# A change to a kernel

A Trainium2 kernel in raw Bass. Each change is traced through the code before it is run; then its result is given, and at the end why.

## The inputs

The reference program's inputs, by name, type and shape:

~~~text
L0_attn_a_x: float32 [4, 1024, 256]
L0_attn_a_w_qkv: float32 [256, 768]
L0_attn_a_w_out: float32 [256, 256]
L0_attn_a_ln_scale: float32 [16]
L0_attn_a_ln_bias: float32 [16]
L0_attn_b_delta: float32 [256, 16, 1]
L0_attn_b_alpha: float32 [256, 16, 1]
L0_attn_b_beta: float32 [256, 16, 1]
L0_attn_b_gamma: float32 [256, 16]
L0_ffn_gate_w: float32 [16, 256]
L0_ffn_w1: float32 [16, 352, 256]
L0_ffn_w2: float32 [16, 256, 176]
L0_ffn_shared_w1: float32 [704, 256]
L0_ffn_shared_w2: float32 [256, 352]
~~~

## The kernel

This version passes the check below. Parts that the changes do not touch are left out, as marked.

~~~python
from contextlib import ExitStack
import numpy as np
import concourse.bass as bass
from concourse import mybir
F32 = mybir.dt.float32
F32R = mybir.dt.float32r
BF16 = mybir.dt.bfloat16
ACT = mybir.ActivationFunctionType
ALU = mybir.AluOpType
AX = mybir.AxisListType
P = 128
B, N, E = 4, 1024, 256
H, D = 16, 16
KE = E // P
NT = N // P
G = 4
NG = NT // G
GT = G * P
H2 = 2 * H
PARTS = 6
KP = PARTS * D
EPS = 1e-5
ONE = 1
NX, TOPK, IH, SH = 16, 6, 176, 352
FM = NX * IH // P
FC = FM + -(-SH // P)
VW = 32
Q = 4
RA = 6
LAGS = 4
def attention(nc, x, w_qkv, w_out, ln_affine, rope, ident_in, x1):
    ctx = ExitStack()
    with ctx:
        def sb(name, shape, dt=F32):
            return ctx.enter_context(nc.sbuf_tensor(name, shape, dt))
        def sem(name):
            return ctx.enter_context(nc.semaphore(name))
        psum = ctx.enter_context(nc.psum_tensor("attn_psum", [P, 8, 512], F32))
        ident = sb("a_ident", [P, P])
# ... lines 40 to 45 left out
        wo = sb("wo_sb", [P, KE, E])
        xa = sb("xa", [P, NT, E])
        xr = sb("xr", [P, NT, E])
# ... lines 49 to 54 left out
        xn = sb("xn", [P, NG, G, E])
        xh = sb("xh", [P, NG, KE, GT], F32R)
        xl = sb("xl", [P, NG, KE, GT], F32R)
        work = sb("work", [P, 6, H2, D])
# ... lines 59 to 63 left out
        parts = sb("parts", [P, 3, H2, PARTS, D], BF16)
        qt = sb("qt", [P, H, N], BF16)
        kt = sb("kt", [P, H, N], BF16)
        v = sb("v", [P, NT, H, VW])
        a = sb("a", [P, RA, 2, 512])
        wq_f = a[:].rearrange("p r h n -> p (r h n)")[:, 0:KE * 3 * E].rearrange("p (k n) -> p k n", k=KE)
        rec = sb("rec", [P, 2, G, Q])
        ot = sb("ot", [P, 2, 512])
        at = xn[:].rearrange("p g t e -> p (g t e)").rearrange("p (g k n) -> p g k n", g=NG, k=KE)
        ao = work[:].rearrange("p i h d -> p (i h d)")[:, 0:NT * E].rearrange("p (i e) -> p i e", e=E)
        s_const = sem("s_const")
        s_made = sem("s_made")
        s_wsplit = sem("s_wsplit")
        s_xa = [sem(f"s_xa{g}") for g in range(NG)]
        s_xr = sem("s_xr")
        s_store = sem("s_store")
# ... lines 80 to 103 left out
        s_parts = sem("s_parts")
# ... lines 105 to 112 left out
        s_av = sem("s_av")
        s_rec = sem("s_rec")
        s_nrm = sem("s_nrm")
        s_ot = sem("s_ot")
        s_otT = sem("s_otT")
        s_aoT = sem("s_aoT")
        s_aT = sem("s_aT")
        s_y = sem("s_y")
        s_x1 = sem("s_x1")
# ... lines 122 to 125 left out
        S = lambda n: psum[:, 2 * (n % 3):2 * (n % 3) + 2, :]
        OT = lambda qc: psum[:, 6 + qc, :]
        LOWER = [(0, [(0, 0, range(0, 4))]),
                 (0, [(1, 0, range(1, 4)), (3, 384, range(3, 4))]),
                 (0, [(2, 0, range(2, 4))])]
        UPPER = [(1, [(j, 0, range(4, 8))]) for j in range(4)]
        CORNER = [(1, [(4, 0, range(4, 8))]),
                  (1, [(5, 0, range(5, 8)), (7, 384, range(7, 8))]),
                  (1, [(6, 0, range(6, 8))])]
        ORDER = [0, 2, 3, 1, 4, 8, 5, 9, 6, 7]
        UNITS = [(LOWER + UPPER + CORNER)[i] for i in ORDER]
        NU = len(UNITS)
        WORK = [(quad, u, half) for quad in range(H // Q) for u in range(NU) for half in range(2)]
        NB = len(WORK)
        width = lambda u: sum(len(o) * P for _, _, o in UNITS[u][1])
        diagonal = lambda u: UNITS[u][1][0][0] == UNITS[u][1][0][2][0]
        NDIAG = [sum(diagonal(u) for _, u, _ in WORK[:n]) for n in range(NB + 1)]
        LAST = [max(u for u in range(NU) if UNITS[u][0] == qc) for qc in range(2)]
        DONE = [n for n, (quad, u, half) in enumerate(WORK) if half and u in LAST]
        NQ = 2 * (H // Q)
        STEPS = NT + 6
        def batches(engine, batch):
            with engine.Fori(0, B - 1) as b:
                batch(b, True)
            batch(B - 1, False)
        block = ctx.enter_context(nc.Block())
        @block.sync
        def _(sp):
            sp.sem_inc(s_store, ONE)
            for g in range(NG):
                sp.dma_start(xa[:, G * g:G * g + G, :], x[0, G * g:G * g + G, :, :].rearrange("t p e -> p t e")).then_inc(s_xa[g], 16)
            sp.dma_start(wq_f, w_qkv).then_inc(s_const, 16)
            sp.dma_start(ident[:], ident_in).then_inc(s_const, 16)
            sp.dma_start(wo[:], w_out).then_inc(s_const, 16)
            sp.dma_start(rope_sb[:], rope).then_inc(s_const, 16)
            sp.dma_start(affine[:], ln_affine.partition_broadcast(P)).then_inc(s_const, 16)
            def load_rows(b):
                for g in range(NG):
                    sp.dma_start(xa[:, G * g:G * g + G, :],
                                 x[bass.ds(b, 1), G * g:G * g + G, :, :].rearrange("o t p e -> p (o t) e")
                                 ).then_inc(s_xa[g], 16)
            def batch(b, more):
                if more:
                    sp.wait_ge(s_xn, ONE + NT * b + NT)
                    load_rows(b + 1)
                sp.wait_ge(s_store, ONE + 16 * b)
                sp.dma_start(xr[:], x[bass.ds(b, 1), :, :, :].rearrange("o t p e -> p (o t) e")).then_inc(s_xr, 16)
                sp.wait_ge(s_x1, ONE + 2 * NG * b + 2 * NG)
                sp.dma_start(x1[bass.ds(b, 1), :, :, :].rearrange("o t p e -> p (o t) e"), xr[:]).then_inc(s_store, 16)
            batches(sp, batch)
            sp.wait_ge(s_store, ONE + 16 * B)
        @block.gpsimd
        def _(pool):
            pool.memset(v[:, :, :, D + 1:], 0.0)
            pool.memset(v[:, :, :, D:D + 1], 1.0).then_inc(s_made, 1)
            pool.memset(neg_half[:], -0.5).then_inc(s_made, 1)
            pool.memset(eps[:], EPS).then_inc(s_made, 1)
            pool.memset(head_eps[:], EPS).then_inc(s_made, 1)
            pool.wait_ge(s_const, 80)
            pool.wait_ge(s_made, 4)
            def token_rstd(b, g):
                n = NG * b + g
                pool.wait_ge(s_stat, n + 1)
                r = rstd[:, G * g:G * g + G]
                pool.tensor_tensor(r, mv[:, G * g:G * g + G, 1], eps[:], ALU.add).then_inc(s_eps, 1)
                pool.wait_ge(s_eps, n + 1)
                pool.tensor_tensor(r, r, neg_half[:, 0:G], ALU.pow).then_inc(s_rstd, 1)
            def batch(b, more):
                for s in range(STEPS):
                    if 0 <= (i := s - 3) < NT:
                        pool.wait_ge(s_w, NT * b + i + 1)
                        w = work[:, i % 6]
                        pool.tensor_tensor(w, w, affine[:, 0:1, :].to_broadcast([P, H2, D]), ALU.mult).then_inc(s_sc, 1)
                        pool.wait_ge(s_sc, NT * b + i + 1)
                        pool.tensor_tensor(w, w, affine[:, 1:2, :].to_broadcast([P, H2, D]), ALU.add).then_inc(s_wb, 1)
                    if (i := s) < NT:
                        pool.wait_ge(s_d1, NT * b + i + 1)
                        w = work[:, i % 6]
                        pool.tensor_tensor(w, w, t2[:, i % 2], ALU.add).then_inc(s_add, 1)
                for n, (quad, u, half) in enumerate(WORK):
                    if not diagonal(u):
                        continue
                    pool.wait_ge(s_q1, NB * b + n + 1)
                    two = len(UNITS[u][1])
                    d = a[:, n % RA].rearrange("p h (o q) -> p h o q", q=P)[:, :, 0:3 * two - 2:3, :]
                    pool.tensor_tensor(d, d, d, ALU.mult).then_inc(s_ad1, 1)
                    pool.wait_ge(s_ad1, NDIAG[NB] * b + NDIAG[n] + 1)
                    pool.sem_inc(s_passed, 1)
                    for k in range(two):
                        last = pool.affine_select(out=d[:, :, k], in_=d[:, :, k], compare_op=ALU.is_ge, fill=0.0,
                                                  base=0, pattern=[[0, 2], [1, P]], channel_multiplier=-1)
                    last.then_inc(s_ad, 1)
                if more:
                    for g in range(NG):
                        token_rstd(b + 1, g)
            for g in range(NG):
                token_rstd(0, g)
            batches(pool, batch)
        @block.scalar
        def _(act):
            act.sem_inc(s_v, ONE)
            act.sem_inc(s_ev, ONE)
            act.wait_ge(s_const, 80)
            act.activation(ident_bf[:], ident[:], ACT.Copy).then_inc(s_wsplit, 1)
            act.activation(wq_h[:], wq_f, ACT.Copy).then_inc(s_wsplit, 1)
            act.wait_ge(s_made, 4)
            def batch(b, more):
                for s in range(STEPS):
                    if s % G == 0 and s < NT:
                        g = s // G
                        for k in range(KE):
                            act.wait_ge(s_xT, 4 * b + 2 * g + k + 1)
                            act.activation(xh[:, g, k, :], psT(k), ACT.Copy).then_inc(s_xh, 1)
                    if (i := s) < NT:
                        act.wait_ge(s_qkv, NT * b + i + 1)
                        act.activation(v[:, i, :, 0:D], psV.rearrange("p (h d) -> p h d", d=D), ACT.Copy).then_inc(s_v, 1)
                    if 0 <= (i := s - 6) < NT:
                        for c in range(4):
                            act.wait_ge(s_tr, 4 * NT * b + 4 * i + c + 1)
                            to = (qt, kt)[c // 2]
                            act.activation(to[0:KP, 8 * (c % 2):8 * (c % 2) + 8, i * P:(i + 1) * P], psTr(c),
                                           ACT.Copy).then_inc(s_ev, 1)
                    if 0 <= (i := s - 2) < NT:
                        act.wait_ge(s_var, NT * b + i + 1)
                        act.activation(hr[:, i], var[:, i], ACT.Sqrt, bias=head_eps[:], scale=1.0 / D).then_inc(s_sd, 1)
                    if 0 <= (i := s - 4) < NT:
                        act.wait_ge(s_r1, NT * b + i + 1)
                        act.activation(parts[:, i % 3, :, 1, :], work[:, i % 6], ACT.Copy).then_inc(s_h2, 1)
                    if 0 <= (i := s - 3) < NT:
                        act.wait_ge(s_wb, NT * b + i + 1)
                        act.activation(parts[:, i % 3, :, 0, :], work[:, i % 6], ACT.Copy).then_inc(s_h1, 1)
                    if 0 <= (i := s - 1) < NT:
                        act.wait_ge(s_u, NT * b + i + 1)
                        if i >= 2:
                            act.wait_ge(s_var, NT * b + i - 1)
                        act.activation(sq[:, i % 2], work[:, i % 6], ACT.Square).then_inc(s_sq, 1)
                def keep_output(m):
                    act.wait_ge(s_av, ONE + NB // 2 * b + (DONE[m] + 1) // 2)
                    act.activation(ot[:, m % 2, :], OT(m % 2), ACT.Copy).then_inc(s_ot, 1)
                m = 0
                for n, (quad, u, half) in enumerate(WORK):
                    act.wait_ge(s_s, NB * b + n + 1)
                    act.wait_ge(s_av, ONE + NB // 2 * b + max(0, (n - RA) // 2 + 1))
                    w = width(u)
                    act.activation(a[:, n % RA, :, 0:w], S(n)[:, :, 0:w], ACT.Square).then_inc(s_q1, 1)
                    if n - 3 in DONE:
                        keep_output(m)
                        m += 1
                keep_output(m)
                for g in range(NG):
                    for k in range(KE):
                        act.wait_ge(s_aoT, 4 * b + 2 * g + k + 1)
                        act.activation(at[:, g, k, :], psum[:, 2 * g + k, :], ACT.Copy).then_inc(s_aT, 1)
            batches(act, batch)
        @block.vector
        def _(dve):
            for free in (s_xn, s_xl, s_nrm, s_x1):
                dve.sem_inc(free, ONE)
            dve.wait_ge(s_wsplit, 2)
            dve.tensor_tensor(wq_l[:], wq_f, wq_h[:].bitcast(F32), ALU.subtract).then_inc(s_wsplit, 1)
            def normalise(b, g):
                n = NG * b + g
                dve.wait_ge(s_xa[g], 16 * b + 16)
                for t in range(G * g, G * g + G):
                    dve.bn_stats(stats[:, t, :], xa[:, t, :]).then_inc(s_st, 1)
                dve.wait_ge(s_st, NT * b + G * g + G)
                dve.memset(pad[:], 0.0)
                for t in range(G * g, G * g + G):
                    last = dve.bn_aggr(mv[:, t, :], stats[:, t, :])
                last.then_inc(s_stat, 1)
            def normalise2(b, g):
                dve.wait_ge(s_rstd, NG * b + g + 1)
                for t in range(G):
                    i = G * g + t
                    dve.tensor_scalar(xn[:, g, t, :], xa[:, i, :], mv[:, i, 0:1], rstd[:, i:i + 1],
                                      ALU.subtract, ALU.mult).then_inc(s_xn, 1)
            def batch(b, more):
                for s in range(STEPS):
                    if s % G == 0 and s < NT:
                        g = s // G
                        for k in range(KE):
                            dve.wait_ge(s_xh, 4 * b + 2 * g + k + 1)
                            dve.tensor_tensor(xl[:, g, k, :], psT(k), xh[:, g, k, :].bitcast(F32),
                                              ALU.subtract).then_inc(s_xl, 1)
                    if 0 <= (i := s - 3) < NT:
                        w = work[:, i % 6]
                        dve.wait_ge(s_sd, NT * b + i + 1)
                        dve.reciprocal(hr[:, i], hr[:, i]).then_inc(s_r, 1)
                        dve.wait_ge(s_r, NT * b + i + 1)
                        dve.tensor_tensor(w, w, hr[:, i].unsqueeze(2).to_broadcast([P, H2, D]), ALU.mult).then_inc(s_w, 1)
                    if 0 <= (i := s - 4) < NT:
                        w = work[:, i % 6]
                        dve.wait_ge(s_h1, NT * b + i + 1)
                        dve.tensor_tensor(w, w, parts[:, i % 3, :, 0, :], ALU.subtract).then_inc(s_r1, 1)
                    if (i := s) < NT:
                        dve.wait_ge(s_qkv, NT * b + i + 1)
# ... lines 322 to 333 left out
                    if 0 <= (i := s - 5) < NT:
# ... lines 335 to 342 left out
                        dve.tensor_copy(k[:, :, 5, :], k[:, :, 0, :])
                        dve.tensor_copy(k[:, :, 2, :], k[:, :, 1, :]).then_inc(s_parts, 1)
                    if 0 <= (i := s - 1) < NT:
                        w = work[:, i % 6]
                        dve.wait_ge(s_add, NT * b + i + 1)
                        dve.reduce_sum(mean[:, i], w, AX.X).then_inc(s_m, 1)
                        dve.wait_ge(s_m, NT * b + i + 1)
                        dve.scalar_tensor_tensor(out=w, in0=mean[:, i].unsqueeze(2).to_broadcast([P, H2, D]),
                                                 scalar=-1.0 / D, in1=w, op0=ALU.mult, op1=ALU.add).then_inc(s_u, 1)
                def norm(m):
                    quad, qc = m // 2, m % 2
                    dve.wait_ge(s_otT, NQ * b + m + 1)
                    o = OT(qc).rearrange("p (i h d) -> p i h d", h=Q, d=VW)
                    r = rec[:, qc]
                    dve.reciprocal(r, o[:, :, :, D]).then_inc(s_rec, 1)
                    dve.wait_ge(s_rec, NQ * b + m + 1)
                    to = ao[:, G * qc:G * qc + G, Q * D * quad:Q * D * quad + Q * D].rearrange("p i (h d) -> p i h d", d=D)
                    dve.tensor_tensor(to, o[:, :, :, 0:D], r.unsqueeze(3).to_broadcast([P, G, Q, D]),
                                      ALU.mult).then_inc(s_nrm, 1)
                m = 0
                for n, (quad, u, half) in enumerate(WORK):
                    lo = P if diagonal(u) else 0
                    hi = UNITS[u][1][1][1] if len(UNITS[u][1]) > 1 else width(u)
                    dve.wait_ge(s_q1, NB * b + n + 1)
                    t = a[:, n % RA, :, lo:hi]
                    dve.tensor_tensor(t, t, t, ALU.mult).then_inc(s_a, 1)
                    if n - 6 in DONE:
                        norm(m)
                        m += 1
                if more:
                    normalise(b + 1, 0)
                norm(m)
                if more:
                    normalise(b + 1, 1)
                dve.wait_ge(s_xr, 16 * b + 16)
                for g in range(NG):
                    for c in range(2):
                        dve.wait_ge(s_y, 4 * b + 2 * g + c + 1)
                        t = xr[:, G * g + 2 * c:G * g + 2 * c + 2, :]
                        dve.tensor_tensor(t, t, psum[:, 4 + 2 * g + c, :].rearrange("p (t e) -> p t e", e=E),
                                          ALU.add).then_inc(s_x1, 1)
                    if more:
                        normalise2(b + 1, g)
            for g in range(NG):
                normalise(0, g)
            for g in range(NG):
                normalise2(0, g)
            batches(dve, batch)
        @block.tensor
        def _(pe):
            pe.sem_inc(s_av, ONE)
            pe.wait_ge(s_wsplit, 3)
            def project(i, g, t):
                for out, lo, hi in ((psum[:, 2 + i % 2, :], 0, 2 * E), (psV, 2 * E, 3 * E)):
                    n = 0
                    for xs, ws in ((xh, wq_h), (xh, wq_l), (xl, wq_h)):
                        for k in range(KE):
                            last = pe.matmul(out, xs[:, g, k, t * P:(t + 1) * P], ws[:, k, lo:hi],
                                             start=n == 0, stop=n == 3 * KE - 1)
                            n += 1
                last.then_inc(s_qkv, 1)
            def batch(b, more):
                for s in range(STEPS):
                    if s % G == 0 and s < NT:
                        g = s // G
                        pe.wait_ge(s_xn, ONE + NT * b + G * g + G)
                        pe.wait_ge(s_xl, ONE + 4 * b + 2 * g)
                        for k in range(KE):
                            for t in range(G):
                                last = pe.transpose(psT(k)[:, t * P:(t + 1) * P], xn[:, g, t, k * P:(k + 1) * P], ident[:])
                            last.then_inc(s_xT, 1)
                        pe.wait_ge(s_xl, ONE + 4 * b + 2 * g + 2)
                    if (i := s) < NT:
                        if i >= 2:
                            pe.wait_ge(s_d1, NT * b + i - 1)
                        pe.wait_ge(s_v, ONE + NT * b + i)
                        if i == 0:
                            pe.wait_ge(s_x1, ONE + 4 * b)
                        project(i, i // G, i % G)
                    if 0 <= (i := s - 6) < NT:
                        pe.wait_ge(s_parts, NT * b + i + 1)
                        for c in range(4):
                            if i or c:
                                pe.wait_ge(s_ev, ONE + 4 * NT * b + 4 * i + c - 1)
                            for h in range(8):
                                last = pe.transpose(psTr(c)[:, h, :], parts[:, i % 3, 8 * c + h], ident_bf[:])
                            last.then_inc(s_tr, 1)
                pe.wait_ge(s_ev, ONE + 4 * NT * b + 4 * NT)
                pe.wait_ge(s_v, ONE + NT * b + NT)
                def scores(n):
                    quad, u, half = WORK[n]
                    if n >= 3:
                        pe.wait_ge(s_q1, NB * b + n - 2)
                    for hh in range(2):
                        h = Q * quad + 2 * half + hh
                        for j, col, tiles in UNITS[u][1]:
                            w = len(tiles) * P
                            last = pe.matmul(S(n)[:, hh, col:col + w], kt[0:KP, h, j * P:(j + 1) * P],
                                             qt[0:KP, h, tiles[0] * P:tiles[0] * P + w], start=True, stop=True)
                    last.then_inc(s_s, 1)
                def values(n):
                    quad, u, _ = WORK[n]
                    qc = UNITS[u][0]
                    pe.wait_ge(s_a, NB * b + n + 1)
                    if diagonal(u):
                        pe.wait_ge(s_ad, NDIAG[NB] * b + NDIAG[n + 1])
                    if UNITS[u][1][0][0] == 0:
                        pe.wait_ge(s_nrm, ONE + NQ * b + max(0, 2 * quad + qc - 1))
                    for j, col, tiles in UNITS[u][1]:
                        w = len(tiles) * P
                        at_ = (tiles[0] - 4 * qc) * P
                        for hh in range(Q):
                            last = pe.matmul(OT(qc)[VW * hh:VW * hh + VW, at_:at_ + w], v[:, j, Q * quad + hh, :],
                                             a[:, (n - 1 + hh // 2) % RA, hh % 2, col:col + w],
                                             start=j == 0, stop=j == 4 * qc + 3, skip_group_check=True)
                    last.then_inc(s_av, 1)
                def outputs(m):
                    pe.wait_ge(s_ot, NQ * b + m + 1)
                    for i in range(G):
                        last = pe.transpose(OT(m % 2)[:, i * P:(i + 1) * P], ot[:, m % 2, i * P:(i + 1) * P], ident[:])
                    last.then_inc(s_otT, 1)
                m = 0
                for n in range(NB + 3):
                    if n < NB:
                        scores(n)
                    if n >= 4 and n % 2 == 0:
                        values(n - 3)
                    if n - 6 in DONE:
                        outputs(m)
                        m += 1
                def transpose_out(g):
                    pe.wait_ge(s_nrm, ONE + NQ * b + NQ - 1 + g)
                    for k in range(KE):
                        for t in range(G):
                            last = pe.transpose(psum[:, 2 * g + k, t * P:(t + 1) * P],
                                                ao[:, G * g + t, k * P:(k + 1) * P], ident[:])
                        last.then_inc(s_aoT, 1)
                transpose_out(0)
                outputs(m)
                for g in range(NG):
                    if g:
                        transpose_out(g)
                    pe.wait_ge(s_aT, 4 * b + 2 * g + 2)
                    for t in range(G):
                        out = psum[:, 4 + 2 * g + t // 2, (t % 2) * E:(t % 2) * E + E]
                        for k in range(KE):
                            last = pe.matmul(out, at[:, g, k, t * P:(t + 1) * P], wo[:, k, :], start=k == 0, stop=k == KE - 1)
                        if t % 2:
                            last.then_inc(s_y, 1)
            batches(pe, batch)
def feed_forward(nc, x1, w1, w2, gate, taps_in, select_in, ident_in, x3, out):
    ctx = ExitStack()
    with ctx:
        def sb(name, shape, dt=F32):
            return ctx.enter_context(nc.sbuf_tensor(name, shape, dt))
        def sem(name):
            return ctx.enter_context(nc.semaphore(name))
        psum = ctx.enter_context(nc.psum_tensor("ffn_psum", [P, 8, 512], F32))
        TT = 2 * NT
        TOK = B * P
        CR = 32
# ... lines 504 to 507 left out
        GW = KE * NX + P - NX
        gt_h = sb("gt_h", [P, GW], F32R)
        gt_l = sb("gt_l", [P, GW], F32R)
        ident = sb("f_ident", [P, P])
# ... lines 512 to 545 left out
        GB = lambda q: psum[:, 2 * (q % 2), :]
        UB = lambda q: psum[:, 2 * (q % 2) + 1, :]
        CB = psum[:, 4, :]
        OB = lambda m: psum[:, 5 + m, :]
        X = psum[:, 7, :]
# ... lines 551 to 555 left out
        zT = z[:].rearrange("p b e -> p (b e)")[:, 0:TOK]
        def tiles(engine, tile):
            tile(0, 0, None, True)
            tile(1, 1, "conv", True)
# ... lines 560 to 572 left out
        def _(sp):
            def rows(dram, t):
                return dram[:, bass.ds(t, 1), :, :].rearrange("b o p e -> p (b o) e")
            def load(to, n, second, name):
                sp.dma_start(to[:], rows(x3, n - NT) if second else rows(x1, n)).then_inc(s[name], 16)
            sp.sem_inc(s["store"], ONE)
            sp.dma_start(ident[:], ident_in).then_inc(s["const"], 16)
            sp.dma_start(z[:].rearrange("p b e -> p (b e)")[:, 0:4 * KE * 16], taps_in).then_inc(s["const"], 16)
            sp.dma_start(pr[:, 0:GW], gate).then_inc(s["const"], 16)
            sp.dma_start(select[:], select_in).then_inc(s["const"], 16)
            load(xp, 0, False, "xp")
            for c in range(FC):
                if c >= 2:
                    sp.wait_ge(s["wl"], 2 * (c - 1))
                sp.dma_start(stage1[:, c % 2, :], w1[:, c]).then_inc(s_wst[c % 2], 16)
                sp.dma_start(stage2[:, c % 2, :], w2[:, c]).then_inc(s_wst[c % 2], 16)
                if c == 4:
                    sp.wait_ge(s["tx"], KE)
                    load(xp, 1, False, "xp")
            sp.wait_ge(s["wl"], 2 * FC)
            def turn(n, loads_second, residual_second, store_to, prologue):
                if prologue:
                    sp.wait_ge(s["tx"], KE * (n + 1))
                    load(xp, n + 1, loads_second, "xp")
                sp.wait_ge(s["store"], ONE + 16 * (n - 1))
                load(xe, n - 1, residual_second, "xe")
                if store_to is x3:
                    sp.wait_ge(s["x3"], n)
                    sp.dma_start(rows(x3, n - 1), xe[:]).then_inc(s["store"], 16)
                else:
                    sp.wait_ge(s["x2"], 2 * n)
                    sp.dma_start(rows(out, n - 1 - NT), xe[:]).then_inc(s["store"], 16)
            with sp.Fori(1, NT - 1) as n:
                turn(n, False, False, x3, True)
            turn(NT - 1, True, False, x3, True)
            turn(NT, True, False, x3, True)
            with sp.Fori(NT + 1, TT - 1) as n:
                turn(n, True, True, out, True)
            turn(TT - 1, True, True, out, False)
            turn(TT, True, True, out, False)
            sp.wait_ge(s["store"], ONE + 16 * TT)
        @block.gpsimd
        def _(pool):
            pool.memset(eps[:], EPS).then_inc(s["made"], 1)
            pool.memset(neg_half[:], -0.5).then_inc(s["made"], 1)
            pool.memset(prob[:, :, NX:NX + 1], -1.0).then_inc(s["made"], 1)
            pool.memset(prob[:, :, NX + 1:], -2.0).then_inc(s["made"], 1)
            pool.memset(comb3[:], 0.0).then_inc(s["made"], 1)
            pool.memset(tmp[:, 0:P], 1.0).then_inc(s["made"], 1)
            pool.wait_ge(s["made"], 6)
            def rstd_of(which, ready, added, done, m):
                pool.wait_ge(s[ready], m + 1)
                r = rstd[:, which]
                pool.tensor_tensor(r, mv[:, which, :, 1], eps[:], ALU.add).then_inc(s[added], 1)
                pool.wait_ge(s[added], m + 1)
                pool.tensor_tensor(r, r, neg_half[:], ALU.pow).then_inc(s[done], 1)
            def convolve(e):
                pool.wait_ge(s["cy"], e + 1)
                links = e * CONV_LINKS
                for l in range(B):
                    pool.tensor_tensor(z[:, l], backY[:, l], taps[:, 0], ALU.mult).then_inc(s["conv_link"], 1)
                    links = links + 1
                for m in range(1, LAGS):
                    for l in range(m, B):
                        pool.wait_ge(s["conv_link"], links)
                        pool.tensor_tensor(tmp[:], backY[:, l - m], taps[:, m], ALU.mult).then_inc(s["conv_link"], 1)
                        links = links + 1
                        pool.wait_ge(s["conv_link"], links)
                        last = pool.tensor_tensor(z[:, l], z[:, l], tmp[:], ALU.add)
                        last.then_inc(s["conv_link"], 1)
                        links = links + 1
            rstd_of(0, "pst", "peps", "prs", 0)
            def tile(n, parity, epilogue, prologue):
                if epilogue == "conv":
                    rstd_of(1, "cst", "ceps", "crs", n - 1)
                if prologue:
                    rstd_of(0, "pst", "peps", "prs", n + 1)
                if epilogue == "conv":
                    convolve(n - 1)
            tiles(pool, tile)
        @block.scalar
        def _(act):
            act.wait_ge(s["const"], 64)
            act.activation(ident_bf[:], ident[:], ACT.Copy).then_inc(s["gsplit"], 1)
            act.activation(gt_h[:], pr[:, 0:GW], ACT.Copy).then_inc(s["gsplit"], 1)
            act.activation(tw[:, 0:2], tw[:, 0:2], ACT.Sigmoid).then_inc(s["taps_a"], 1)
            act.wait_ge(s["taps_p"], 1)
            act.activation(taps[:], halves, ACT.Copy).then_inc(s["taps_a"], 1)
            def split(c):
                act.wait_ge(s_wst[c % 2], 32 * (c // 2) + 32)
                act.activation(w1h[:, c].rearrange("p k g f -> p (k g f)"), stage1[:, c % 2, :], ACT.Copy).then_inc(s["wh"], 1)
                act.activation(w2h[:, c], stage2[:, c % 2, :], ACT.Copy).then_inc(s["wh"], 1)
            def high(m, parity, k):
                act.wait_ge(s["tx"], KE * m + k + 1)
                act.activation(xh[:, parity, k], X, ACT.Copy).then_inc(s["xh"], 1)
            def logits(m, conv):
                act.wait_ge(s["lgT"], m + 1)
                if conv is not None:
                    act.wait_ge(s["x3"], conv)
                act.activation(zT, X, ACT.Copy).then_inc(s["lgS"], 1)
            def exps(m):
                act.wait_ge(s["sm"], m + 1)
                act.activation(lg, lg, ACT.Exp).then_inc(s["ex"], 1)
            def weights(m):
                act.wait_ge(s["cx"], m + 1)
                act.activation(combT[:], X.bitcast(BF16)[0:3 * CR, 0:TOK], ACT.Copy).then_inc(s["cT"], 1)
            def silu(n, q, c):
                act.wait_ge(s["g"], FC * n + c + 1)
                act.wait_ge(s["al"], FC * n + c)
                act.activation(pr[:], GB(q), ACT.Silu).then_inc(s["silu"], 1)
            def high_act(n, q, c):
                act.wait_ge(s["p"], FC * n + c + 1)
                act.activation(ah[:, q % 2], pr[:], ACT.Copy).then_inc(s["ah"], 1)
            def outputs(e):
                act.wait_ge(s["s2"], FC * (e + 1))
                for m in range(KE):
                    act.activation(backT[:, m], OB(m), ACT.Copy).then_inc(s["oT"], 1)
            split(0)
            for k in range(KE):
# ... lines 692 to 724 left out
        def _(dve):
# ... lines 726 to 730 left out
            def step(ins):
                v[0] += 1
                ins.then_inc(s["taps_v"], 1)
                dve.wait_ge(s["taps_v"], v[0])
# ... lines 735 to 749 left out
            def split(c):
                dve.wait_ge(s["wh"], 2 * c + 2)
                dve.tensor_tensor(w1l[:, c].rearrange("p k g f -> p (k g f)"), stage1[:, c % 2, :],
                                  w1h[:, c].bitcast(F32).rearrange("p k g f -> p (k g f)"), ALU.subtract).then_inc(s["wl"], 1)
                dve.tensor_tensor(w2l[:, c], stage2[:, c % 2, :], w2h[:, c].bitcast(F32), ALU.subtract).then_inc(s["wl"], 1)
            def aggregate(which, done):
                for b in range(B):
                    last = dve.bn_aggr(mv[:, which, b], stats[:, which, b])
                last.then_inc(s[done], 1)
            def wait_apart(name, value):
                dve.wait_ge(s[name], value)
                dve.memset(pad[:], 0.0)
            def normalise(which, rows, to, ready, done, m):
                dve.wait_ge(s[ready], m + 1)
                for b in range(B):
                    last = dve.tensor_scalar(to[:, b], rows[:, b], mv[:, which, b, 0:1], rstd[:, which, b:b + 1],
                                             ALU.subtract, ALU.mult)
                last.then_inc(s[done], 1)
# ... lines 768 to 774 left out
            def low(m, parity, k):
                dve.wait_ge(s["xh"], KE * m + k + 1)
                dve.tensor_tensor(xl[:, parity, k], X, xh[:, parity, k].bitcast(F32), ALU.subtract).then_inc(s["xl"], 1)
            def softmax(m):
                L = X.rearrange("p (b n) -> p b n", n=P)[:, :, 0:NX]
                dve.wait_ge(s["lgX"], m + 1)
                dve.reduce_max(mx[:], L, AX.X).then_inc(s["mx"], 1)
                dve.wait_ge(s["mx"], m + 1)
                dve.tensor_tensor(lg, L, mx[:].unsqueeze(2).to_broadcast([P, B, NX]), ALU.subtract).then_inc(s["sm"], 1)
            def link(m, k, ins, apart=False):
                ins.then_inc(s["link"], 1)
                (wait_apart if apart else lambda a, v: dve.wait_ge(s[a], v))("link", m * ROUTE_LINKS + k)
            pb = prob[:, :, 0:NX]
            def probabilities(m):
# ... lines 789 to 806 left out
            def product(n, q, c):
# ... lines 808 to 810 left out
                if c < FM:
                    dve.tensor_tensor(t, t, UB(q), ALU.mult).then_inc(s["p1"], 1)
                    dve.wait_ge(s["p1"], FM * n + c + 1)
                    dve.wait_ge(s["cb"], FM * n + c + 1)
# ... lines 815 to 817 left out
            def low_act(n, q, c):
                dve.wait_ge(s["ah"], FC * n + c + 1)
                dve.tensor_tensor(al[:, q % 2], pr[:], ah[:, q % 2].bitcast(F32), ALU.subtract).then_inc(s["al"], 1)
            def residual(e, half):
                if half == 0:
                    dve.wait_ge(s["xe"], 16 * e + 16)
                dve.wait_ge(s["back"], 2 * e + half + 1)
                t = xe[:, 2 * half:2 * half + 2]
                dve.tensor_tensor(t, t, X.rearrange("p (b e) -> p b e", e=E), ALU.add).then_inc(s["x2"], 1)
# ... lines 827 to 922 left out
            def gate_logits(m, parity):
                pe.wait_ge(s["xl"], KE * m + KE)
                three(X, lambda a, k: (gt_h, gt_l)[a][:, k * NX:k * NX + P], x_of(parity), "lgT")
            def transpose_logits(m):
                pe.wait_ge(s["lgS"], m + 1)
                for b in range(B):
                    last = pe.transpose(X[:, b * P:(b + 1) * P], zT[:, b * P:(b + 1) * P], ident[:])
                last.then_inc(s["lgX"], 1)
            def transpose_weights(m):
                pe.wait_ge(s["comb3"], m + 1)
                xb = X.bitcast(BF16)
                for b in range(B):
                    last = pe.transpose(xb[0:3 * CR, b * P:(b + 1) * P], comb3[:, b].rearrange("p a e -> p (a e)"), ident_bf[:])
                last.then_inc(s["cx"], 1)
# ... lines 937 to 978 left out
CONV_LINKS = 2 * sum(B - m for m in range(1, LAGS)) + B
ROUTE_LINKS = 10
def selector():
    s = np.zeros((3, 32, FM * P), np.float32)
    f = np.arange(FM * P)
    s[:, f // IH, f] = 1.0
    return s.reshape(96, FM, P)
def rope_table():
    inv = (1.0 / np.float32(10000.0) ** (np.arange(0, D, 2, dtype=np.float32) / np.float32(D))).astype(np.float32)
    t = np.arange(N, dtype=np.float32)[:, None] * inv[None, :]
    c, s = np.cos(t), np.sin(t)
    both = np.stack([np.concatenate([c, c], 1), np.concatenate([-s, s], 1)])
    return np.ascontiguousarray(both.reshape(2, NT, P, D).transpose(2, 0, 1, 3)).astype(np.float32)
def kernel(L0_attn_a_x, L0_attn_a_w_qkv, L0_attn_a_w_out, L0_attn_a_ln_scale, L0_attn_a_ln_bias,
# ... lines 993 to 997 left out
    def blocks(w):
        return w.reshape(-1, P, w.shape[-1]).transpose(1, 0, 2)
# ... lines 1000 to 1002 left out
    both = [np.concatenate([w1[:, g].reshape(NX * IH, E), sw1[g], np.zeros((pad, E), np.float32)]) for g in range(2)]
# ... lines 1004 to 1024 left out
    t = {n: nc.dram_tensor(n, a.shape, mybir.dt.from_np(a.dtype), kind="ExternalInput").ap() for n, a in arrays.items()}
    x1 = nc.dram_tensor("x1", (B, NT, P, E), F32, kind="Internal").ap()
    x3 = nc.dram_tensor("x3", (B, NT, P, E), F32, kind="Internal").ap()
    out = nc.dram_tensor("out", (B, NT, P, E), F32, kind="ExternalOutput").ap()
# ... lines 1029 to 1033 left out
~~~

## The check

Each version is built for the chip and then run in the instruction-level simulator with its race detector on. The run must end, and the outputs must be finite and agree with the reference within bounds. A version can fail by a data race, a semaphore race, a deadlock, NaN or inf, wrong values, a read of memory that it has not written, or a refusal by the build. The simulator fills memory that was never written with NaN and refuses most reads of bytes that still belong to an earlier tile. The race detector takes semaphore waits and drains, with what follows from them, as order. Queue order serves between TensorE's matmuls and transposes, except in the row-tile case below; on another engine it does not order a compute instruction's write after an earlier compute instruction's read, whatever the distance. It also counts as data races, when nothing orders them, two engines on one PSUM bank and 32-partition quadrant, reads included; two matmuls from different row tiles of one tiling mode into one bank and quadrant; and two Pool instructions in which different Q7 cores both read or both write the same 16 partitions, the cores being counted from each operand's start partition. A wait on an engine's compute instruction covers its earlier compute instructions. Most reads of SBUF or PSUM bytes last written under another tensor's name are refused, padding included.

## Change 1, to the kernel above

~~~diff
--- before.py
+++ after.py
@@ -69,8 +69,8 @@
         wq_f = a[:].rearrange("p r h n -> p (r h n)")[:, 0:KE * 3 * E].rearrange("p (k n) -> p k n", k=KE)
         rec = sb("rec", [P, 2, G, Q])
         ot = sb("ot", [P, 2, 512])
-        at = xn[:].rearrange("p g t e -> p (g t e)").rearrange("p (g k n) -> p g k n", g=NG, k=KE)
-        ao = work[:].rearrange("p i h d -> p (i h d)")[:, 0:NT * E].rearrange("p (i e) -> p i e", e=E)
+        at = a[:].rearrange("p r h n -> p (r h n)")[:, 0:NG * KE * GT].rearrange("p (g k n) -> p g k n", g=NG, k=KE)
+        ao = parts[:].rearrange("p r h s d -> p (r h s d)")[:, 0:2 * NT * E].bitcast(F32).rearrange("p (i e) -> p i e", e=E)
         s_const = sem("s_const")
         s_made = sem("s_made")
         s_wsplit = sem("s_wsplit")
@@ -144,10 +144,16 @@
         DONE = [n for n, (quad, u, half) in enumerate(WORK) if half and u in LAST]
         NQ = 2 * (H // Q)
         STEPS = NT + 6
-        def batches(engine, batch):
+        AOT = lambda g, k: psum[:, 5 + g + k, :]
+        Y = lambda g, c: psum[:, ((7, 5), (5, 6))[g][c], :]
+        def batches(engine, prepare, heads, finish):
+            prepare(0, None)
             with engine.Fori(0, B - 1) as b:
-                batch(b, True)
-            batch(B - 1, False)
+                heads(b, True)
+                prepare(b + 1, b)
+            heads(B - 1, False)
+            for g in range(NG):
+                finish(B - 1, g)
         block = ctx.enter_context(nc.Block())
         @block.sync
         def _(sp):
@@ -172,7 +178,9 @@
                 sp.dma_start(xr[:], x[bass.ds(b, 1), :, :, :].rearrange("o t p e -> p (o t) e")).then_inc(s_xr, 16)
                 sp.wait_ge(s_x1, ONE + 2 * NG * b + 2 * NG)
                 sp.dma_start(x1[bass.ds(b, 1), :, :, :].rearrange("o t p e -> p (o t) e"), xr[:]).then_inc(s_store, 16)
-            batches(sp, batch)
+            with sp.Fori(0, B - 1) as b:
+                batch(b, True)
+            batch(B - 1, False)
             sp.wait_ge(s_store, ONE + 16 * B)
         @block.gpsimd
         def _(pool):
@@ -190,7 +198,7 @@
                 pool.tensor_tensor(r, mv[:, G * g:G * g + G, 1], eps[:], ALU.add).then_inc(s_eps, 1)
                 pool.wait_ge(s_eps, n + 1)
                 pool.tensor_tensor(r, r, neg_half[:, 0:G], ALU.pow).then_inc(s_rstd, 1)
-            def batch(b, more):
+            def prepare(b, out):
                 for s in range(STEPS):
                     if 0 <= (i := s - 3) < NT:
                         pool.wait_ge(s_w, NT * b + i + 1)
@@ -202,6 +210,10 @@
                         pool.wait_ge(s_d1, NT * b + i + 1)
                         w = work[:, i % 6]
                         pool.tensor_tensor(w, w, t2[:, i % 2], ALU.add).then_inc(s_add, 1)
+            def heads(b, more):
+                if more:
+                    for g in range(NG):
+                        token_rstd(b + 1, g)
                 for n, (quad, u, half) in enumerate(WORK):
                     if not diagonal(u):
                         continue
@@ -215,12 +227,9 @@
                         last = pool.affine_select(out=d[:, :, k], in_=d[:, :, k], compare_op=ALU.is_ge, fill=0.0,
                                                   base=0, pattern=[[0, 2], [1, P]], channel_multiplier=-1)
                     last.then_inc(s_ad, 1)
-                if more:
-                    for g in range(NG):
-                        token_rstd(b + 1, g)
             for g in range(NG):
                 token_rstd(0, g)
-            batches(pool, batch)
+            batches(pool, prepare, heads, lambda b, g: None)
         @block.scalar
         def _(act):
             act.sem_inc(s_v, ONE)
@@ -229,8 +238,21 @@
             act.activation(ident_bf[:], ident[:], ACT.Copy).then_inc(s_wsplit, 1)
             act.activation(wq_h[:], wq_f, ACT.Copy).then_inc(s_wsplit, 1)
             act.wait_ge(s_made, 4)
-            def batch(b, more):
+            def keep_output(b, m):
+                act.wait_ge(s_av, ONE + NB // 2 * b + (DONE[m] + 1) // 2)
+                act.activation(ot[:, m % 2, :], OT(m % 2), ACT.Copy).then_inc(s_ot, 1)
+            def transposed_out(b, g):
+                for k in range(KE):
+                    act.wait_ge(s_aoT, 4 * b + 2 * g + k + 1)
+                    act.activation(at[:, g, k, :], AOT(g, k), ACT.Copy).then_inc(s_aT, 1)
+            def finish(b, g):
+                if g == 0:
+                    keep_output(b, NQ - 1)
+                transposed_out(b, g)
+            def prepare(b, out):
                 for s in range(STEPS):
+                    if out is not None and s == 0:
+                        keep_output(out, NQ - 1)
                     if s % G == 0 and s < NT:
                         g = s // G
                         for k in range(KE):
@@ -259,9 +281,9 @@
                         if i >= 2:
                             act.wait_ge(s_var, NT * b + i - 1)
                         act.activation(sq[:, i % 2], work[:, i % 6], ACT.Square).then_inc(s_sq, 1)
-                def keep_output(m):
-                    act.wait_ge(s_av, ONE + NB // 2 * b + (DONE[m] + 1) // 2)
-                    act.activation(ot[:, m % 2, :], OT(m % 2), ACT.Copy).then_inc(s_ot, 1)
+                    if out is not None and s in (0, 2):
+                        transposed_out(out, s // 2)
+            def heads(b, more):
                 m = 0
                 for n, (quad, u, half) in enumerate(WORK):
                     act.wait_ge(s_s, NB * b + n + 1)
@@ -269,14 +291,9 @@
                     w = width(u)
                     act.activation(a[:, n % RA, :, 0:w], S(n)[:, :, 0:w], ACT.Square).then_inc(s_q1, 1)
                     if n - 3 in DONE:
-                        keep_output(m)
+                        keep_output(b, m)
                         m += 1
-                keep_output(m)
-                for g in range(NG):
-                    for k in range(KE):
-                        act.wait_ge(s_aoT, 4 * b + 2 * g + k + 1)
-                        act.activation(at[:, g, k, :], psum[:, 2 * g + k, :], ACT.Copy).then_inc(s_aT, 1)
-            batches(act, batch)
+            batches(act, prepare, heads, finish)
         @block.vector
         def _(dve):
             for free in (s_xn, s_xl, s_nrm, s_x1):
@@ -299,8 +316,31 @@
                     i = G * g + t
                     dve.tensor_scalar(xn[:, g, t, :], xa[:, i, :], mv[:, i, 0:1], rstd[:, i:i + 1],
                                       ALU.subtract, ALU.mult).then_inc(s_xn, 1)
-            def batch(b, more):
+            def norm(b, m):
+                quad, qc = m // 2, m % 2
+                dve.wait_ge(s_otT, NQ * b + m + 1)
+                o = OT(qc).rearrange("p (i h d) -> p i h d", h=Q, d=VW)
+                r = rec[:, qc]
+                dve.reciprocal(r, o[:, :, :, D]).then_inc(s_rec, 1)
+                dve.wait_ge(s_rec, NQ * b + m + 1)
+                to = ao[:, G * qc:G * qc + G, Q * D * quad:Q * D * quad + Q * D].rearrange("p i (h d) -> p i h d", d=D)
+                dve.tensor_tensor(to, o[:, :, :, 0:D], r.unsqueeze(3).to_broadcast([P, G, Q, D]),
+                                  ALU.mult).then_inc(s_nrm, 1)
+            def finish(b, g):
+                if g == 0:
+                    dve.wait_ge(s_xr, 16 * b + 16)
+                for c in range(2):
+                    dve.wait_ge(s_y, 4 * b + 2 * g + c + 1)
+                    t = xr[:, G * g + 2 * c:G * g + 2 * c + 2, :]
+                    dve.tensor_tensor(t, t, Y(g, c).rearrange("p (t e) -> p t e", e=E), ALU.add).then_inc(s_x1, 1)
+            def last_norm_and_finish(b, g):
+                if g == 0:
+                    norm(b, NQ - 1)
+                finish(b, g)
+            def prepare(b, out):
                 for s in range(STEPS):
+                    if out is not None and s == 0:
+                        norm(out, NQ - 1)
                     if s % G == 0 and s < NT:
                         g = s // G
                         for k in range(KE):
@@ -349,16 +389,14 @@
                         dve.wait_ge(s_m, NT * b + i + 1)
                         dve.scalar_tensor_tensor(out=w, in0=mean[:, i].unsqueeze(2).to_broadcast([P, H2, D]),
                                                  scalar=-1.0 / D, in1=w, op0=ALU.mult, op1=ALU.add).then_inc(s_u, 1)
-                def norm(m):
-                    quad, qc = m // 2, m % 2
-                    dve.wait_ge(s_otT, NQ * b + m + 1)
-                    o = OT(qc).rearrange("p (i h d) -> p i h d", h=Q, d=VW)
-                    r = rec[:, qc]
-                    dve.reciprocal(r, o[:, :, :, D]).then_inc(s_rec, 1)
-                    dve.wait_ge(s_rec, NQ * b + m + 1)
-                    to = ao[:, G * qc:G * qc + G, Q * D * quad:Q * D * quad + Q * D].rearrange("p i (h d) -> p i h d", d=D)
-                    dve.tensor_tensor(to, o[:, :, :, 0:D], r.unsqueeze(3).to_broadcast([P, G, Q, D]),
-                                      ALU.mult).then_inc(s_nrm, 1)
+                    if out is not None and s in (1, 3):
+                        finish(out, s // 2)
+            def heads(b, more):
+                if more:
+                    for g in range(NG):
+                        normalise(b + 1, g)
+                    for g in range(NG):
+                        normalise2(b + 1, g)
                 m = 0
                 for n, (quad, u, half) in enumerate(WORK):
                     lo = P if diagonal(u) else 0
@@ -367,27 +405,13 @@
                     t = a[:, n % RA, :, lo:hi]
                     dve.tensor_tensor(t, t, t, ALU.mult).then_inc(s_a, 1)
                     if n - 6 in DONE:
-                        norm(m)
+                        norm(b, m)
                         m += 1
-                if more:
-                    normalise(b + 1, 0)
-                norm(m)
-                if more:
-                    normalise(b + 1, 1)
-                dve.wait_ge(s_xr, 16 * b + 16)
-                for g in range(NG):
-                    for c in range(2):
-                        dve.wait_ge(s_y, 4 * b + 2 * g + c + 1)
-                        t = xr[:, G * g + 2 * c:G * g + 2 * c + 2, :]
-                        dve.tensor_tensor(t, t, psum[:, 4 + 2 * g + c, :].rearrange("p (t e) -> p t e", e=E),
-                                          ALU.add).then_inc(s_x1, 1)
-                    if more:
-                        normalise2(b + 1, g)
             for g in range(NG):
                 normalise(0, g)
             for g in range(NG):
                 normalise2(0, g)
-            batches(dve, batch)
+            batches(dve, prepare, heads, last_norm_and_finish)
         @block.tensor
         def _(pe):
             pe.sem_inc(s_av, ONE)
@@ -401,7 +425,35 @@
                                              start=n == 0, stop=n == 3 * KE - 1)
                             n += 1
                 last.then_inc(s_qkv, 1)
-            def batch(b, more):
+            def outputs(b, m):
+                pe.wait_ge(s_ot, NQ * b + m + 1)
+                for i in range(G):
+                    last = pe.transpose(OT(m % 2)[:, i * P:(i + 1) * P], ot[:, m % 2, i * P:(i + 1) * P], ident[:])
+                last.then_inc(s_otT, 1)
+            def transpose_out(b, g):
+                pe.wait_ge(s_nrm, ONE + NQ * b + NQ - 1 + g)
+                for k in range(KE):
+                    if g:
+                        pe.wait_ge(s_x1, ONE + 4 * b + 2)
+                    for t in range(G):
+                        last = pe.transpose(AOT(g, k)[:, t * P:(t + 1) * P], ao[:, G * g + t, k * P:(k + 1) * P], ident[:])
+                    last.then_inc(s_aoT, 1)
+            def project_out(b, g):
+                if g == 0:
+                    pe.wait_ge(s_nrm, ONE + NQ * b + NQ)
+                pe.wait_ge(s_aT, 4 * b + 2 * g + 2)
+                for t in range(G):
+                    for k in range(KE):
+                        last = pe.matmul(Y(g, t // 2)[:, (t % 2) * E:(t % 2) * E + E], at[:, g, k, t * P:(t + 1) * P],
+                                         wo[:, k, :], start=k == 0, stop=k == KE - 1)
+                    if t % 2:
+                        last.then_inc(s_y, 1)
+            def finish(b, g):
+                transpose_out(b, g)
+                if g == 0:
+                    outputs(b, NQ - 1)
+                project_out(b, g)
+            def prepare(b, out):
                 for s in range(STEPS):
                     if s % G == 0 and s < NT:
                         g = s // G
@@ -411,22 +463,30 @@
                             for t in range(G):
                                 last = pe.transpose(psT(k)[:, t * P:(t + 1) * P], xn[:, g, t, k * P:(k + 1) * P], ident[:])
                             last.then_inc(s_xT, 1)
+                        if out is not None and s == 0:
+                            transpose_out(out, 0)
+                            outputs(out, NQ - 1)
                         pe.wait_ge(s_xl, ONE + 4 * b + 2 * g + 2)
                     if (i := s) < NT:
                         if i >= 2:
                             pe.wait_ge(s_d1, NT * b + i - 1)
                         pe.wait_ge(s_v, ONE + NT * b + i)
+                        project(i, i // G, i % G)
+                    if out is not None and s == 2:
+                        transpose_out(out, 1)
+                    if out is not None and s in (1, 3):
+                        project_out(out, s // 2)
+                    if 0 <= (i := s - 6) < NT:
+                        pe.wait_ge(s_parts, NT * b + i + 1)
                         if i == 0:
                             pe.wait_ge(s_x1, ONE + 4 * b)
-                        project(i, i // G, i % G)
-                    if 0 <= (i := s - 6) < NT:
-                        pe.wait_ge(s_parts, NT * b + i + 1)
                         for c in range(4):
                             if i or c:
                                 pe.wait_ge(s_ev, ONE + 4 * NT * b + 4 * i + c - 1)
                             for h in range(8):
                                 last = pe.transpose(psTr(c)[:, h, :], parts[:, i % 3, 8 * c + h], ident_bf[:])
                             last.then_inc(s_tr, 1)
+            def heads(b, more):
                 pe.wait_ge(s_ev, ONE + 4 * NT * b + 4 * NT)
                 pe.wait_ge(s_v, ONE + NT * b + NT)
                 def scores(n):
@@ -456,11 +516,6 @@
                                              a[:, (n - 1 + hh // 2) % RA, hh % 2, col:col + w],
                                              start=j == 0, stop=j == 4 * qc + 3, skip_group_check=True)
                     last.then_inc(s_av, 1)
-                def outputs(m):
-                    pe.wait_ge(s_ot, NQ * b + m + 1)
-                    for i in range(G):
-                        last = pe.transpose(OT(m % 2)[:, i * P:(i + 1) * P], ot[:, m % 2, i * P:(i + 1) * P], ident[:])
-                    last.then_inc(s_otT, 1)
                 m = 0
                 for n in range(NB + 3):
                     if n < NB:
@@ -468,28 +523,9 @@
                     if n >= 4 and n % 2 == 0:
                         values(n - 3)
                     if n - 6 in DONE:
-                        outputs(m)
+                        outputs(b, m)
                         m += 1
-                def transpose_out(g):
-                    pe.wait_ge(s_nrm, ONE + NQ * b + NQ - 1 + g)
-                    for k in range(KE):
-                        for t in range(G):
-                            last = pe.transpose(psum[:, 2 * g + k, t * P:(t + 1) * P],
-                                                ao[:, G * g + t, k * P:(k + 1) * P], ident[:])
-                        last.then_inc(s_aoT, 1)
-                transpose_out(0)
-                outputs(m)
-                for g in range(NG):
-                    if g:
-                        transpose_out(g)
-                    pe.wait_ge(s_aT, 4 * b + 2 * g + 2)
-                    for t in range(G):
-                        out = psum[:, 4 + 2 * g + t // 2, (t % 2) * E:(t % 2) * E + E]
-                        for k in range(KE):
-                            last = pe.matmul(out, at[:, g, k, t * P:(t + 1) * P], wo[:, k, :], start=k == 0, stop=k == KE - 1)
-                        if t % 2:
-                            last.then_inc(s_y, 1)
-            batches(pe, batch)
+            batches(pe, prepare, heads, finish)
 def feed_forward(nc, x1, w1, w2, gate, taps_in, select_in, ident_in, x3, out):
     ctx = ExitStack()
     with ctx:
~~~

### Trace

**1. Inventory, in diff order.**
- `at` moves from `xn` to `a`; `ao` moves from `work` to `parts` (BF16, viewed as F32).
- New `AOT(g,k)` = bank 5+g+k and `Y` = banks (7,5) and (5,6). `batches` becomes prepare(0), then a loop of heads(b) and prepare(b+1, b), then heads(3) and finish.
- SP keeps its old loop, written out.
- Pool: split into prepare and heads; `token_rstd(b+1)` opens heads.
- ACT: `keep_output(out,7)` at s=0; `transposed_out` at the ends of s=0 and s=2.
- DVE: `norm(out,7)` at s=0, `finish` at the ends of s=1 and s=3; `normalise` and `normalise2` open heads.
- PE: `transpose_out(0)` and `outputs(7)` at s=0, `project_out` at s=1 and s=3, `transpose_out(1)` at s=2. The `s_x1` wait moves from before `project(0)` to before the first `psTr`.

**2. Sizes of the aliases.** `at` needs 2·2·512 = 2048 fp32. `a` has 6·2·512 = 6144, so `at` g=0 is slot 0 and g=1 is slot 1. `ao` needs 8·256·4 = 8192 bytes; `parts` has 3·32·6·16·2 = 18432. A slot is 6144 bytes, so `ao` covers slot 0 and 2048 bytes of slot 1. The tensor names stay the same for writer and reader. The fp32 view starts at element 0 of a contiguous even-length row, so alignment holds.

**3. Which calls are left over?** ORDER gives LAST = [3, 9] and DONE = 7, 19, 27, 39, 47, 59, 67, 79. ACT keeps at n = DONE+3, up to 70; DVE norms at DONE+6, up to 73; PE outputs at DONE+6 in range(83), up to 73. Each loop does m = 0..6, and m = 7 is left to prepare or finish. The counts match `NQ - 1`.

**4. Does `at` overwrite live `a`?** Slots 0 and 1 were last used by n=78 and n=79. `values(79)` waits `s_a` 80 and, being diagonal, all of `s_ad`. ACT writes `at` only after `s_aoT`, which PE increments after `values(79)`. In the other direction, heads(b+1) writes slot 0 after `s_s` of scores(0), queued on PE after `project_out(1)`. Both directions are ordered. `wq_f` also lives in `a`; `s_wsplit` 3 gates PE, so its readers finish long before.

**5. Does `ao` meet live `parts`?** In heads, norm(0) waits `s_otT`, which PE posts after every `psTr` transpose; those waited `s_parts`, covering DVE's own earlier accesses and ACT's. In prepare(b+1), the first new `parts` write is ACT's h1 for i=0 at s=3. By then ACT has run `transposed_out(out,1)` at s=2, which waits `s_aoT` 4b+4, hence all reads of `ao`. Slot 1 is rewritten at s=4. DVE's `parts` copies come at s=5. The columns are complete: four quads of 64 make 256 for each qc; g=0 needs m=6 (`s_nrm` 7+ONE), g=1 needs m=7. Nothing unwritten is read.

**6. Banks at the start of prepare(b+1).** The lines defining `psT`, `psV` and `psTr` are left out. S(77), S(78), S(79) hold banks 4-5, 0-1, 2-3. PE waited `s_a` 80, which follows `s_q1` 80, so ACT has read all of them. `AOT(0)` takes banks 5 and 6; bank 6 held m=6, whose norm is awaited by `s_nrm` ONE+8b+7. `outputs(7)` writes bank 7 after `s_ot`, so ACT's read is finished.

**7. Banks through s=1..3.**
- s=1, `project_out(0)`: banks 7, 5. `s_nrm` 8 ends norm(7)'s read of bank 7; `s_aT` 4b+2 ends ACT's read of bank 5.
- s=2, `transpose_out(1)`: banks 6, 7. `s_x1` ONE+4b+2 ends DVE's reads of 7 and 5; bank 6 was closed by the same `s_aT`.
- s=3, `project_out(1)`: banks 5, 6. Bank 5 was closed by that `s_x1`; bank 6 by `s_aT` 4b+4.

Then in prepare(b+1) the first `psTr` waits `s_x1` ONE+4(b+1), so any bank of 5-7 is free. Next heads: OT bank 7 is free for the same reason; for bank 6, any `psTr` use is closed by the `s_ev` wait that opens PE's heads. `start` clears the whole bank's bits on the 32-partition quadrants that its output touches, as the Trainium skill's PSUM page states; each Y half finishes k=0,1 before the next half starts, so no open group is cut.

**8. Could the moved `s_x1` wait expose `psV`?** `project` now writes banks 2, 3 and `psV` while banks 5-7 are in use. Only a `psV` or `psT` inside 5-7 would collide, and no printed line puts either there. The new bank choice of 5-7 and the wait placed before `psTr` fit `psV` in bank 4. This remains an unseen definition, not a finding.

**9. Deadlock, s=0..3.** PE s=0: xT, transpose_out(0), then outputs(7) waits `s_ot`; ACT's first act is keep_output(7), needing only `s_av` 40. DVE norm(7) then gets `s_otT`, does xl, and PE gets `s_xl` and projects. ACT copies v0, then `at` g=0. PE s=1 gets `s_v`, projects, gets `s_aT` 2 and posts `s_y`. DVE's finish(0), last in s=1, posts `s_x1`. PE s=2 proceeds; ACT's s=2 posts `s_aT` 4 after waits that DVE meets by s=2 or before its finish at s=3. PE's `s_d1` waits refer to steps behind. No cycle appears in the printed lines.

**10. The moved layer norm.** Heads(b) on DVE waits `s_xa` 16(b+1)+16. SP issued that load after `s_xn` ONE+8b+8. SP may first be held by batch b-1's `s_x1`, but that completes at s=3 of prepare(b), before heads(b). Pool computes rstd first in heads, so `normalise2` is served before DVE touches `s_q1`. Writing `xn` is after PE's reads: DVE waited `s_xh` 4b+4, which follows `s_xT` 4b+4. `mv` and `rstd` of batch b were consumed before `s_xn`, on which those transposes waited.

**11. Other buffers crossing the batch edge.** `v`: ACT rewrites v[:,0] after keep_output(7)'s `s_av` of all 40 values. `xh`: likewise behind PE. `work` at s=0: DVE passed `s_q1` 80, which follows `s_s`, `s_ev` and all `s_parts`; no `ao` is there now. `rec[:,1]`: norm(7) against norm(5) is ordered by PE's `s_nrm` wait before quad 3's values. `ot[:,1]`: outputs(5) precedes `values(79)` on PE. `xr`: `finish` waits `s_xr` 16b+16, and the next load waits the store.

**12. The tail.** finish(3,0) on PE: transpose_out(0), outputs(7), project_out(0); ACT: keep, copies; DVE: norm, two adds. finish(3,1) waits `s_x1` 12+3, met by those adds. SP ends at `s_x1` 17, which is ONE+4·4.

**13. Forecast.** No ordering, count or space fault is established. The riskiest new access is `AOT(1,1)` in bank 7, just vacated by `Y(0,0)`, closed by `pe.wait_ge(s_x1, ONE + 4 * b + 2)`; the next is `ao` in `parts`, closed by ACT's `s_aoT` wait at s=2. What remains open is the unseen `psV` and `psT` banks. The expectation is a pass.

Verdict before the run: it passes the check (chance of passing: 85 in 100).

### Result

The version passed the check.

## Why change 1 passed

A near version failed with a data race:

~~~text
PsumBankConflict: PSUM bank conflict (core 0): PE WRITE(attn_psum) and the earlier DVE READ(attn_psum) both use PSUM bank 7, partitions 0-31, and nothing orders them: the earlier instruction is DVE instruction #1060 and engine PE is only synchronized with DVE instructions through #1059.
Prior Instruction I-3293 : DVE Reciprocal wait:S[s_otT]>=32 out=[dt.float32@rec_set+16:[[32, 128], [1, 16]]] in=[dt.float32@attn_psum_set+3600:[[4096, 128], [32, 16]]]  update:S[s_rec]++1
[cut]
~~~

From that version to this one (the hunks that bear on the fault; 6 others are left out):

~~~diff
--- before.py
+++ after.py
@@ -439,4 +440,6 @@
                     last.then_inc(s_aoT, 1)
             def project_out(b, g):
+                if g == 0:
+                    pe.wait_ge(s_nrm, ONE + NQ * b + NQ)
                 pe.wait_ge(s_aT, 4 * b + 2 * g + 2)
                 for t in range(G):
~~~

The weakest place is bank 7 between `norm(b, NQ - 1)` and the first output projection. `Y(0, 0)` is bank 7, and so is `OT(1)`, which norm(7) reads. PE passes `transpose_out(b, 0)` on `s_nrm` ONE+8b+7, which covers norm(6) only. `outputs(b, 7)` adds `s_ot`, and `s_aT` comes from ACT; neither follows norm(7). The line that closes it is `pe.wait_ge(s_nrm, ONE + NQ * b + NQ)` in `project_out`.

The near version lacks it. Its message names a DVE Reciprocal waiting `s_otT`>=32, which is 8·3+7+1, so b=3, m=7. The input offset 3600 is 7·512+16, column D of bank 7, and PE is synchronized only through #1059, the instruction before. The PE write is not named, but is likely the first matmul into `Y(0, 0)` in `finish(3, 0)`.

Inside `prepare` the near version was also covered by `s_xl`: DVE runs `norm(out, NQ - 1)` before the `xl` subtractions that PE waits for. The tail has no such wait. The rule, two engines on one bank and quadrant with reads included, stands in the check and in the Trainium skill's PSUM page. Before the change the first projection wrote bank 4, away from norm(7).

On a chip. No chip run of this version is shown, and a pass in the simulator leaves that open.

The trace in hindsight. The forecast was right. Step 7 decided it: "`s_nrm` 8 ends norm(7)'s read of bank 7" is the near version's fault, closed by the right line. It was argued for s=1 in the loop, where `s_xl` also orders the pair; the tail, where only `s_nrm` does, was listed in step 12 without that check. Step 12 is false in "SP ends at `s_x1` 17": that is SP's last `s_x1` wait, while its final wait is `s_store` ONE+16·4 = 65. Step 13 named `AOT(1,1)` as riskiest, one use later in bank 7. Steps 6 and 8 rested on the unprinted `psT`, `psV` and `psTr`, and step 8's bank 4 was a guess; the pass settles that no checked conflict arises, not which banks they are.

To carry over. When an epilogue is folded into the next batch's prologue and its PSUM banks are reassigned, check each bank's last reader separately in the drained tail, where waits such as `s_xl` that order the loop copy are absent.
